# A change to a kernel

A Trainium2 kernel in raw Bass. Each change is traced through the code before it is run; then its result is given, and at the end why.

## The inputs

The reference program's inputs, by name, type and shape:

~~~text
x: float32 [12500, 64]
src: int32 [400000]
dst: int32 [400000]
edge_attr_32: float32 [400000, 32]
L0_gnn_u: float32 [16, 32]
L0_gnn_W1: float32 [192, 64]
L0_gnn_b1: float32 [64]
L0_gnn_W2: float32 [160, 64]
L0_gnn_b2: float32 [64]
L1_gnn_W1: float32 [64, 64]
L1_gnn_b1: float32 [64]
L1_gnn_We1: float32 [32, 64]
L1_gnn_be1: float32 [64]
L1_gnn_bias1: float32 [64]
L1_gnn_W2: float32 [64, 64]
L1_gnn_b2: float32 [64]
L1_gnn_We2: float32 [32, 64]
L1_gnn_be2: float32 [64]
L1_gnn_bias2: float32 [64]
L1_gnn_g1: float32 [64]
L1_gnn_beta1: float32 [64]
L1_gnn_g2: float32 [64]
L1_gnn_beta2: float32 [64]
~~~

## The kernel

This version passes the check below. Parts that the changes do not touch are left out, as marked.

~~~python
import concourse.bass as bass
from concourse import mybir
from contextlib import ExitStack
N, E, P, F, C, G = 12500, 400000, 128, 64, 32, 32
TILES = E // P
S = 5
STEPS = TILES // S
RING = 4
HEAD = 1 + RING
ITERS = (STEPS - HEAD) // RING
assert STEPS == HEAD + ITERS * RING
USES = [len(range(u, STEPS, RING)) for u in range(RING)]
NB = -(-N // P)
NPAD = NB * P
GB = 7
NG = NB // GB
GW = GB * F
REST = N - (NB - 1) * P
PARTS = 3
WIN = PARTS * F // 2
STACK = 3
SPAN = NPAD + P
W0 = F + C
CAT = F + C + 2
ROWS = 125
PER = TILES // ROWS
SCRATCH = 3 * PER * P
EPS = 1e-5
def build(nc, a, out):
    fp32, i32, bf16 = mybir.dt.float32, mybir.dt.int32, mybir.dt.bfloat16
    ALU, ACT, AX = mybir.AluOpType, mybir.ActivationFunctionType, mybir.AxisListType
    ctx = ExitStack()
    with ctx:
        def sb(name, shape, dt=fp32):
            return ctx.enter_context(nc.sbuf_tensor(name, shape, dt))
        def ps(name, shape):
            return ctx.enter_context(nc.psum_tensor(name, shape, fp32))
        def sem(name):
            return ctx.enter_context(nc.semaphore(name))
        def dram(name, shape, dt=fp32):
            return nc.dram_tensor(name, shape, dt).ap()
        source_table = [dram(f"source_table{l}", (NPAD, F)) for l in range(3)]
# ... lines 43 to 47 left out
        along = sb("along", [P, P])
        tri = sb("tri", [P, P])
        ident = sb("ident", [P, P])
        before = sb("before", [P, P])
# ... lines 52 to 68 left out
        first = sb("first", [P, NB + 1])
# ... lines 70 to 100 left out
        tile_rows = xflat[:, 0:2 * GB * P].bitcast(i32).rearrange("p (h q e) -> p h q e", h=2, e=P)
        is_less = xflat[:, 2 * GB * P:3 * GB * P].rearrange("p (q e) -> p q e", e=P)
        xt = sb("xt", [F, 2, GB * P])
        b_rows = sb("b_rows", [P, 2, GB, F])
        index = sb("index", [P, RING, S], i32)
        rows = sb("rows", [P, RING, S, F])
        at = 0
        def part(n, parts=P):
            nonlocal at
            at += n
            return scratch[0:parts, at - n:at]
        eat = part(RING * 2 * P, STACK * C).rearrange("p (u n e) -> p u n e", u=RING, n=2)
# ... lines 113 to 116 left out
        hit = sb("hit", [P, 2, S, P])
        summed_in = sb("summed_in", [P, 2, S, F])
        message = sb("message", [P, RING, S, W0])
        node_idx = sb("node_idx", [P, 2, GB], i32)
        fetched = sb("fetched", [P, 2, GB, W0])
        cat = sb("cat", [P, 2, GB, CAT])
        window_b = window.rearrange("p u s w -> p (u s w)").bitcast(bf16)\
            .rearrange("p (u s w) -> p u s w", u=RING, s=S)
        terms_b = by_rank[:, 0:NB * WIN].bitcast(bf16).rearrange("p (b w) -> p b w", b=NB)
        def within(of, at, n, parts=P):
            return of[:, :, :, :].rearrange("p u s w -> p (u s w)")[0:parts, at:at + n]
        cat_t = sb("cat_t", [CAT, 2, GB * P])
# ... lines 129 to 136 left out
        pre_ps = ps("pre_ps", [P, 2, 512])
        sum_ps = ps("sum_ps", [P, 4, 512])
        turn_ps = sum_ps[:, 2:4, :]
        out_ps = ps("out_ps", [P, 512])
        stat_ps = ps("stat_ps", [P, 512])
        turn = turn_ps.rearrange("p h n -> p (h n)")
        stage = [of[:, 0:GB * W0].rearrange("p (q w) -> p q w", w=W0) for of in
                 (rows.rearrange("p u s f -> p (u s f)"), hit.rearrange("p h s e -> p (h s e)"))]
        pre_wide = pre_ps[:, :, :].rearrange("p h n -> p (h n)")
        weights_in = sem("weights_in")
        firsts_in = sem("firsts_in")
        dst_in = sem("dst_in")
        xt_in = [sem(f"xt_in{h}") for h in range(2)]
        xn_in = sem("xn_in")
        tile_rows_in = [sem(f"tile_rows_in{h}") for h in range(2)]
        b_out = [sem(f"b_out{h}") for h in range(2)]
# ... lines 153 to 181 left out
        places_kept = sem("places_kept")
        cleared = sem("cleared")
        slot = range(RING)
        index_in = {u: sem(f"index_in_{u}") for u in (0, 2)}
        rows_in = [[sem(f"rows_in{l}_{u}") for u in slot] for l in range(3)]
        eat_in = {u: sem(f"eat_in_{u}") for u in (0, 2)}
        ea_in = [sem(f"ea_in_{u}") for u in slot]
        window_in = [sem(f"window_in_{u}") for u in slot]
        place_row_in = [sem(f"place_row_in_{u}") for u in slot]
# ... lines 191 to 193 left out
        pre_done = sem("pre_done")
        added = sem("added")
        message_made = sem("message_made")
# ... lines 197 to 200 left out
        tile_summed = [sem(f"tile_summed{l}") for l in range(3)]
        tile_added = [sem(f"tile_added{l}") for l in range(3)]
# ... lines 203 to 229 left out
        class Count:
            def __init__(self, engine, own):
                self.engine, self.own, self.base, self.n = engine, own, 0, 0
            def note(self, ins):
                ins.then_inc(self.own, 1)
                self.n += 1
            def wait(self):
                self.engine.wait_ge(self.own, self.base + self.n)
            def link(self, ins):
                self.note(ins)
                self.wait()
        def loop(engine, times, body, count=None, per=None):
            start = count.n if count else 0
            body(0, True)
# ... lines 244 to 252 left out
                count.base, count.n = 0, begin + times * per
        class Step:
            def __init__(self, i, j):
                self.i, self.j = i, j
                self.number, self.slot, self.turn = i * RING + j, j % RING, i + j // RING
                self.half = j % 2
                self.pair = self.slot - self.half
            def __add__(self, d):
                return Step(self.i, self.j + d)
            @property
            def opens_pair(self):
                return self.half == 0
            @property
            def both(self):
                return 1 if isinstance(self.number, int) and self.number == STEPS - 1 else 2
            @property
            def real(self):
                return not isinstance(self.number, int) or 0 <= self.number < STEPS
            def loads(self, l, each=16):
                return (self.turn + l * USES[self.slot]) * each + each
            def pair_loads(self, l=0):
                return (self.turn + l * USES[self.pair]) * 16 + 16
        def pipeline(engine, body, lead=0, lag=0):
            for n in range(-lead, HEAD):
                body(Step(0, n))
            tail = -(-lead // RING) or 1
            with engine.Fori(1, ITERS + 1 - tail) as i:
                for j in range(1, RING + 1):
                    body(Step(i, j))
            for n in range(STEPS - tail * RING, STEPS + lag):
                body(Step(0, n))
        def wait(engine, on, value):
            if not isinstance(value, int) or value > 0:
                engine.wait_ge(on, value)
        def column(table, k):
            return table[:, bass.ds(k, 1)]
        def over(row, shape, axis):
            return row.unsqueeze(axis).to_broadcast(shape)
        block = ctx.enter_context(nc.Block())
        def wait_for_table(engine, l):
            if l == 0:
                engine.wait_ge(b_out[1], 16 * NG // 2)
            else:
                engine.wait_ge(table_out[l - 1], 16 * (NG, NG // 2)[l - 1])
        def store_b(sp, g):
            sp.dma_start(source_table[0][g * GB * P:(g + 1) * GB * P, :].rearrange("(b p) f -> p b f", p=P),
                         b_rows[:, g % 2, :, :]).then_inc(b_out[g % 2], 16)
        def turned(g):
            to = (turn, pre_wide)[g % 2]
            return to[:, 0:GB * P].rearrange("p (q w) -> p q w", w=P)
        @block.sync
        def _(sp):
            rank_regs = [ctx.enter_context(sp.register(f"rank{s}")) for s in range(S)]
            sp.dma_start(tile_firsts[:, :], a["first_steps"].rearrange("(q c) -> q c", c=PER)).then_inc(firsts_in, 16)
            loads = [
                (w_ab[:, 0:F], a["L0_gnn_W1"][0:F, :]), (w_ab[:, F:2 * F], a["L0_gnn_W1"][F:2 * F, :]),
                *((w_edge[n * C:(n + 1) * C, n * F:(n + 1) * F], a["L0_gnn_W1"][2 * F:2 * F + C, :]) for n in range(STACK)),
# ... lines 310 to 326 left out
            for to, of in loads:
                sp.dma_start(to, of).then_inc(weights_in, 16)
            assert len(loads) == N_WEIGHTS
            sp.dma_start(dst_i, a["dst_steps"].rearrange("(q c) e -> q (c e)", c=PER)).then_inc(dst_in, 16)
            sp.dma_start(tile_behind[:, :], a["behind_steps"].rearrange("(q c) -> q c", c=PER)).then_inc(dst_in, 16)
            for g in range(NG):
                h = g % 2
                if g >= 2:
                    sp.wait_ge(ab_done, g - 1)
                sp.dma_start(xt[:, h, :], a["x_t"][:, g * GB * P:(g + 1) * GB * P]).then_inc(xt_in[h], 16)
                if g >= 1:
                    sp.wait_ge(ab_kept, g)
                    store_b(sp, g - 1)
            sp.wait_ge(ab_kept, NG)
            store_b(sp, NG - 1)
            def load_index(m):
                sp.dma_start(index[:, m.slot:m.slot + m.both, :], a["src_steps"][bass.ds(m.number, m.both), :, :]
                             .rearrange("k p s -> p k s")).then_inc(index_in[m.slot], 16)
            for n in range(0, RING, 2):
                load_index(Step(0, n))
            sp.wait_ge(places_b_made, 1)
            sp.dma_start(place_rows.rearrange("(q c) e -> q (c e)", c=PER), places_b).then_inc(places_out, 16)
# ... lines 349 to 360 left out
            for h in range(2):
                sp.wait_ge(b_out[h], 16 * NG // 2)
            for l in range(3):
                if l:
                    wait_for_table(sp, l)
                def steps(at, l=l):
                    m = at + 6
                    early = l == 0 and isinstance(m.number, int) and m.number < RING
                    if m.real and m.opens_pair and not early:
                        for u in range(2):
                            wait(sp, rows_in[l][m.slot + u], m.turn * (16 * S))
                        load_index(m)
                    m = at + 5
                    if l == 0 and m.real:
                        wait(sp, pre_done, m.number - RING + 1)
                        sp.reg_load(rank_regs, tile_ranks[:, bass.ds(m.number * S, S)])
                        for s in range(S):
                            r = sp.snap(rank_regs[s], min_val=0, max_val=NPAD)
                            sp.dma_start(window[:, m.slot, s, :], ranked[bass.ds(r, P), :])\
                                .then_inc(window_in[m.slot], 16)
                        wait(sp, spread_made, m.number - RING + 1)
                        sp.dma_start(place_row[:, m.slot, :], place_rows[bass.ds(m.number * S, S), :]
                                     .rearrange("s e -> (s e)").partition_broadcast(P))\
                            .then_inc(place_row_in[m.slot], 16)
                    m = at + 4
                    if l == 0 and m.real and m.opens_pair:
                        wait(sp, pre_done, m.number - RING + 2)
                        sp.dma_start(eat[:, m.slot:m.slot + m.both, :, :],
                                     a["edge_t_steps"][bass.ds(m.number, m.both), :, :, :]
                                     .rearrange("k c n e -> c k n e")).then_inc(eat_in[m.slot], 16)
                    if l == 1 and m.real:
                        wait(sp, tile_summed[l], (m.number - RING + 1) * S)
                        sp.dma_start(message[:, m.slot, :, F:W0], a["edge_steps"][bass.ds(m.number, 1), :, :, :]
                                     .rearrange("k p s c -> (k p) s c")).then_inc(ea_in[m.slot], 16)
                pipeline(sp, steps, lead=6)
                for g in range(NG):
                    sp.wait_ge(rank_kept[l], g + 1)
                    sp.dma_start(sums[l][g * GB * P:(g + 1) * GB * P, :].rearrange("(b p) w -> p b w", p=P),
# ... lines 399 to 426 left out
        def _(pool):
            for m in (tri, ident, before, shift, wrap, ones):
                nc.gpsimd.memset(m[:, :], 0.0 if m in (ident, shift, wrap) else 1.0).then_inc(pool_step, 1)
            nc.gpsimd.memset(unreal[:, :], -1.0).then_inc(pool_step, 1)
            exact = dict(allow_small_or_imprecise_dtypes=True)
            nc.gpsimd.iota(along[:, :], pattern=[[1, P]], base=0, channel_multiplier=0, **exact).then_inc(consts, 1)
            nc.gpsimd.iota(node[:, :], pattern=[[P, NB]], base=0, channel_multiplier=1, **exact).then_inc(consts, 1)
            nc.gpsimd.iota(lane[:, :], pattern=[[1, 1]], base=0, channel_multiplier=1, **exact).then_inc(consts, 1)
            pool.wait_ge(pool_step, 7)
            for m, op, fill, base, ch, st in ((tri, ALU.is_ge, 0.0, 0, 1, -1), (ident, ALU.not_equal, 1.0, 0, 1, -1),
                                              (before, ALU.is_ge, 0.0, -1, -1, 1), (shift, ALU.not_equal, 1.0, -1, 1, -1),
                                              (wrap, ALU.not_equal, 1.0, P - 1, 1, -1),
                                              (unreal, ALU.is_ge, 0.0, -REST, 1, 0)):
                nc.gpsimd.affine_select(out=m[:, :], in_=m[:, :], compare_op=op, fill=fill, base=base,
                                        pattern=[[st, P]], channel_multiplier=ch).then_inc(consts, 1)
            pool.wait_ge(tile_known, 1)
            dst_rows = a["dst_rows"]
            for g in range(NG):
                if g >= 2:
                    pool.wait_ge(rows_compared, g - 1)
                for q in range(GB):
                    b = g * GB + q
                    nc.gpsimd.indirect_dma_start(
                        tile_rows[:, g % 2, q, :], None, dst_rows[:, :],
                        bass.IndirectOffsetOnAxis(ap=tile_of[:, b:b + 1], axis=0)).then_inc(tile_rows_in[g % 2], 16)
            pool.wait_ge(place_known, 1)
            pool.wait_ge(ab_kept, NG)
            pool.wait_ge(term_low, NG)
            for b in range(NB):
                nc.gpsimd.indirect_dma_start(
                    ranked[:, :], bass.IndirectOffsetOnAxis(ap=place[:, b:b + 1], axis=0),
                    terms[:, b, :], None).then_inc(ranked_out, 16)
            for h in range(2):
                pool.wait_ge(b_out[h], 16 * NG // 2)
            for l in range(3):
                def steps(at, l=l):
                    wait(pool, added if l == 0 else tile_summed[l],
                         (at.number - RING + 1) * (1 if l == 0 else S))
                    pool.wait_ge(index_in[at.pair], at.pair_loads(l))
                    pool.nop(nofuse=True)
                    for s in range(S):
                        to = message[:, at.slot, s, 0:F] if l == 1 else rows[:, at.slot, s, :]
                        nc.gpsimd.indirect_dma_start(
                            to, None, source_table[l][:, :],
                            bass.IndirectOffsetOnAxis(ap=index[:, at.slot, s:s + 1], axis=0))\
                            .then_inc(rows_in[l][at.slot], 16)
                pipeline(pool, steps)
                for g in range(NG):
                    h = g % 2
                    if g >= 2:
                        pool.wait_ge(cat_made[l], g - 1)
                    nc.gpsimd.tensor_copy(node_idx[:, h, :], rank_i[:, g * GB:(g + 1) * GB]).then_inc(idx_copied[l], 1)
                    pool.wait_ge(idx_copied[l], g + 1)
                    pool.wait_ge(sums_out[l][h], 16 * (g // 2 + 1))
                    pool.nop(nofuse=True)
                    for q in range(GB):
                        nc.gpsimd.indirect_dma_start(
                            fetched[:, h, q, 0:width[l]], None, sums[l][0:(g + 1) * GB * P, :],
                            bass.IndirectOffsetOnAxis(ap=node_idx[:, h, q:q + 1], axis=0))\
                            .then_inc(fetched_in[l][h], 16)
        @block.tensor
        def _(pe):
# ... lines 489 to 495 left out
            mm(stat_ps[:, 128:128 + NB], before[:, :], t[0][:, :], start=True, stop=True)
            mm(stat_ps[:, 256:256 + NB], ones[:, :], t[0][:, :], start=True, stop=True).then_inc(prefixed, 1)
            pe.wait_ge(weights_in, 16 * N_WEIGHTS)
            pe.wait_ge(globals_ready, 1)
# ... lines 500 to 512 left out
            mm(stat_ps[:, 0:NB], shift[:, :], first[:, 0:NB], start=True, stop=False)
            mm(stat_ps[:, 0:NB], wrap[:, :], first[:, 1:NB + 1], start=False, stop=True).then_inc(last_ps, 1)
            pe.wait_ge(some_known, 1)
            mm(stat_ps[:, 128:128 + NB], before[:, :], some[:, :], start=True, stop=True)
            mm(stat_ps[:, 256:256 + NB], ones[:, :], some[:, :], start=True, stop=True).then_inc(rank_ps, 1)
            pe.wait_ge(moves_known, 1)
            mm(out_ps[0:ROWS, 0:1], tri[0:ROWS, 0:ROWS], moves_upto[:, PER - 1:PER], start=True, stop=True)\
# ... lines 520 to 526 left out
                nc.tensor.transpose(turn_ps[:, c % 2, 0:ROWS], starts[:, c * P:(c + 1) * P], ident[0:ROWS, 0:ROWS])\
                    .then_inc(places_turned, 1)
            def before_relu(m):
                pe.wait_ge(eat_in[m.pair], m.pair_loads())
                wait(pe, added, m.number - 1)
                pe.wait_ge(spread_made, m.number + 1)
                pe.wait_ge(window_in[m.slot], m.loads(0, 16 * S))
                for q in range(0, S, STACK):
                    n = min(STACK, S - q)
                    mm(pre_ps[:, m.half, q * F:(q + n) * F], eat[0:n * C, m.slot, q // STACK, :],
                       w_edge[0:n * C, 0:n * F], start=True, stop=False)
                    for s in range(q, q + n):
                        for c in range(PARTS):
                            one = mm(pre_ps[:, m.half, s * F:(s + 1) * F], spread[:, m.half, s, :],
                                     window_b[:, m.slot, s, c * F:(c + 1) * F], start=False,
                                     stop=(c == PARTS - 1 and s == q + n - 1))
                one.then_inc(pre_done, 1)
            for l in range(3):
                w = width[l]
                def steps(at, l=l, w=w):
                    if l == 0 and (at + 2).real:
                        before_relu(at + 2)
                    if not at.real:
                        return
                    if l == 0:
                        pe.wait_ge(message_made, at.number + 1)
                    else:
                        pe.wait_ge(rows_in[l][at.slot], at.loads(0, 16 * S))
                        if l == 1:
                            pe.wait_ge(ea_in[at.slot], at.loads(0))
                    pe.wait_ge(hit_made[l], at.number + 1)
                    for s in range(S):
                        wait(pe, tile_added[l], at.number * S + (s - 3))
                        mm(sum_ps[0:w, (at.j * S + s) % 4, 0:P], (message if l < 2 else rows)[:, at.slot, s, 0:w],
                           hit[:, at.half, s, :], start=True, stop=True).then_inc(tile_summed[l], 1)
                pipeline(pe, steps, lead=2 if l == 0 else 0)
                pe.wait_ge(tile_added[l], TILES)
                for g in range(NG):
                    if g >= 2:
# ... lines 566 to 596 left out
                def column_sums(g, l, opens=False):
                    pe.wait_ge(node_kept[l], g + 1)
                    mm(stat_ps[:, 0:GW], ones[:, :], conv[:, bass.ds(g * GB, GB), :].rearrange("p q f -> p (q f)"),
                       start=opens, stop=False)
                loop(pe, NG // 2, groups)
                if l:
# ... lines 603 to 606 left out
                    def square_sums(i, peeled, l=l):
                        for h in range(2):
                            pe.wait_ge(squared[l], i * 2 + h + 1)
                            mm(stat_ps[:, 0:GW], ones[:, :], z[:, h, :, :].rearrange("p q f -> p (q f)"),
                               start=(peeled and h == 0), stop=False).then_inc(square_used[l], 1)
                    loop(pe, NG // 2, square_sums)
                    mm(stat_ps[:, (GB - 1) * F:GW], unreal[:, :], z[:, 1, GB - 1, :], start=False, stop=True)\
                        .then_inc(stat_done, 1)
        @block.scalar
        def _(act):
            copy = nc.scalar.copy
            for g in range(NG):
                h = g % 2
                of = (turn, pre_wide)[h][:, 0:GB * P].rearrange("p (q w) -> p q w", w=P)
                act.wait_ge(ab_done, g + 1)
                if g >= 2:
                    act.wait_ge(term_low, g - 1)
                copy(y[:, h, :, :], of[:, :, 0:F])
                copy(terms_b[:, g * GB:(g + 1) * GB, 0:F], of[:, :, 0:F]).then_inc(term_high, 1)
                if g >= 2:
                    act.wait_ge(b_out[h], 16 * (g // 2))
                copy(b_rows[:, h, :, :], of[:, :, F:P]).then_inc(ab_kept, 1)
                act.wait_ge(term_rest, g + 1)
                copy(terms_b[:, g * GB:(g + 1) * GB, F:2 * F], y[:, h, :, :]).then_inc(term_mid, 1)
            for l in range(3):
                w = width[l]
                def steps(at):
                    act.wait_ge(added, at.number + 1)
                    wait(act, tile_summed[0], (at.number - RING + 1) * S)
                    nc.scalar.activation(message[:, at.slot, :, 0:F], summed_in[:, at.half, :, :], ACT.Relu)\
                        .then_inc(message_made, 1)
                if l == 0:
                    pipeline(act, steps)
                for g in range(NG):
                    act.wait_ge(rank_turned[l], g + 1)
                    if g >= 2:
                        act.wait_ge(sums_out[l][g % 2], 16 * (g // 2))
                    copy(stage[g % 2][:, :, 0:w], turned(g)[:, :, 0:w]).then_inc(rank_kept[l], 1)
                def groups(i, peeled, l=l):
                    for h in range(2):
                        g = i * 2 + h
                        act.wait_ge(cat_turned[l], g + 1)
                        if not peeled:
                            act.wait_ge(node_out[l], i * 2 + h - 1)
                        copy(cat_t[:, h, :], turn[0:CAT, 0:GB * P]).then_inc(cat_t_made[l], 1)
                        if l == 0 and not (peeled and h == 0):
                            root(g - 1)
                def root(g):
                    act.wait_ge(var_made, g + 1)
                    nc.scalar.activation(m7[:, 3, :], m7[:, 2, :], ACT.Sqrt, bias=eps[:, :], scale=1.0 / F)\
                        .then_inc(dev_made, 1)
# ... lines 658 to 660 left out
                if l:
                    def squares(i, peeled, l=l):
                        for h in range(2):
                            g = i * 2 + h
                            act.wait_ge(centred[l], g + 1)
                            if not peeled:
                                act.wait_ge(square_used[l], i * 2 + h - 1)
                            nc.scalar.activation(z[:, h, :, :], conv[:, bass.ds(g * GB, GB), :], ACT.Square)\
                                .then_inc(squared[l], 1)
                    loop(act, NG // 2, squares)
                    act.wait_ge(bn_var_made, l)
                    nc.scalar.activation(dev[:, :], var[:, :], ACT.Sqrt, bias=eps[:, :], scale=1.0 / N)\
                        .then_inc(bn_dev_made, 1)
            def last_roots(i, peeled):
                act.wait_ge(last_var_made, i + 1)
                nc.scalar.activation(m14[:, 3, :], m14[:, 2, :], ACT.Sqrt, bias=eps[:, :], scale=1.0 / F)\
                    .then_inc(last_dev_made, 1)
            loop(act, NG // 2, last_roots)
        @block.vector
        def _(dve):
            V = nc.vector
            count = Count(dve, dve_step)
            link = count.link
            def after_norm(src, centre, result, m, n, var_sem, dev_sem, done, g):
                wide = [P, n, F]
                link(V.tensor_reduce(m[:, 0, :], src, AX.X, ALU.add))
                link(V.tensor_scalar(m[:, 1, :], m[:, 0, :], 1.0 / F, None, ALU.mult))
                link(V.tensor_tensor(centre, src, over(m[:, 1, :], wide, 2), ALU.subtract))
                link(V.tensor_tensor(src, centre, centre, ALU.mult))
                V.tensor_reduce(m[:, 2, :], src, AX.X, ALU.add).then_inc(var_sem, 1)
                dve.wait_ge(dev_sem, g + 1)
                link(V.reciprocal(m[:, 4, :], m[:, 3, :]))
                V.tensor_tensor(result, centre, over(m[:, 4, :], wide, 2), ALU.mult).then_inc(done, 1)
            def prefix():
                link(V.tensor_copy(t[1][:, :], stat_ps[:, 256:256 + NB]))
                link(V.tensor_tensor_scan(t[2][:, :], ones[:, 0:NB], t[1][:, :], 0.0, ALU.mult, ALU.add))
                link(V.tensor_tensor(t[3][:, :], t[2][:, :], t[1][:, :], ALU.subtract))
                link(V.tensor_tensor(t[3][:, :], t[3][:, :], stat_ps[:, 128:128 + NB], ALU.add))
# ... lines 699 to 736 left out
            def compare(i, peeled):
                for h in range(2):
# ... lines 739 to 748 left out
                    link(V.tensor_tensor(is_less, tile_rows[:, h, :, :],
                                         over(node[:, bass.ds(g * GB, GB)], [P, GB, P], 2), ALU.is_lt))
                    V.tensor_reduce(t[5][:, bass.ds(g * GB, GB)], is_less, AX.X, ALU.add).then_inc(rows_compared, 1)
            loop(dve, NG // 2, compare, count)
            dve.wait_ge(rows_compared, NG)
# ... lines 754 to 765 left out
            link(V.tensor_tensor(t[5][:, :], t[5][:, :], some[:, :], ALU.mult))
            V.tensor_tensor(place[:, :], t[5][:, :], t[4][:, :], ALU.add).then_inc(place_known, 1)
            dve.wait_ge(row_moves_ps, 1)
            link(V.tensor_copy(row_moves[:, :], out_ps[0:ROWS, 0:1]))
# ... lines 770 to 776 left out
            for l in range(3):
# ... lines 778 to 780 left out
                    dve.wait_ge(places_kept, PER)
                    dve.wait_ge(ranks_in, 16)
                V.memset(by_rank[:, :], 0.0).then_inc(by_rank_cleared, 1)
                def steps(at, l=l, w=w):
                    o, m = at + 3, at + 1
                    if at.real:
                        dve.reg_load(add_regs, tile_ranks[:, bass.ds(at.number * S, S)])
                    if l == 0 and o.real:
                        dve.wait_ge(place_row_in[o.slot], o.loads(0))
                        wait(dve, pre_done, o.number - 1)
                        V.tensor_scalar(spread[:, o.half, :, :].rearrange("p s e -> p (s e)"), place_row[:, o.slot, :],
                                        lane[:, 0:1], None, ALU.is_equal).then_inc(spread_made, 1)
                    if l == 0 and m.real:
                        dve.wait_ge(pre_done, m.number + 1)
                        dve.wait_ge(rows_in[0][m.slot], m.loads(0, 16 * S))
                        wait(dve, message_made, m.number - 1)
                        V.tensor_tensor(summed_in[:, m.half, :, :].rearrange("p s f -> p (s f)"),
                                        pre_ps[:, m.half, 0:S * F],
                                        rows[:, m.slot, :, :].rearrange("p s f -> p (s f)"), ALU.add)\
                            .then_inc(added, 1)
                    if m.real:
                        wait(dve, tile_summed[l], (m.number - 1) * S)
                        V.tensor_tensor(hit[:, m.half, :, :], over(along[:, :], [P, S, P], 1),
                                        over(edge_place[:, bass.ds(m.number * S, S)], [P, S, P], 2), ALU.is_equal)\
                            .then_inc(hit_made[l], 1)
                    if at.real:
                        for s in range(S):
                            r = dve.snap(add_regs[s], min_val=0, max_val=NPAD)
                            at_rank = by_rank[0:w, bass.ds(r, P)]
                            dve.wait_ge(tile_summed[l], at.number * S + s + 1)
                            if isinstance(at.number, int) and at.number == 0 and s == 0:
                                dve.wait_ge(by_rank_cleared, l + 1)
                            else:
                                dve.wait_ge(tile_added[l], at.number * S + s)
                            V.tensor_tensor(at_rank, at_rank, sum_ps[0:w, (at.j * S + s) % 4, 0:P], ALU.add)\
                                .then_inc(tile_added[l], 1)
                pipeline(dve, steps, lead=3 if l == 0 else 1)
                def inputs_of(i, h, l):
                    g = i * 2 + h
                    blocks = bass.ds(g * GB, GB)
                    dve.wait_ge(fetched_in[l][h], i * (16 * GB) + 16 * GB)
                    mask = some[:, blocks]
                    if l == 0:
                        V.tensor_tensor(cat[:, h, :, 0:F], fetched[:, h, :, 0:F], over(mask, [P, GB, F], 2),
                                        ALU.mult).then_inc(cat_made[l], 1)
                    else:
                        if l == 1:
                            link(V.tensor_tensor(edge_cat[:, blocks, 0:C], fetched[:, h, :, F:W0],
                                                 over(mask, [P, GB, C], 2), ALU.mult))
                        count.note(V.tensor_tensor(cat[:, h, :, 0:F], fetched[:, h, :, 0:F],
                                                   over(mask, [P, GB, F], 2), ALU.mult))
                        V.tensor_copy(cat[:, h, :, F:CAT], edge_cat[:, blocks, :])
                        count.wait()
                        V.tensor_tensor(cat[:, h, :, 0:F], cat[:, h, :, 0:F], (xn if l == 1 else conv)[:, blocks, :],
                                        ALU.add).then_inc(cat_made[l], 1)
                def outputs_of(i, h, l):
                    g = i * 2 + h
# ... lines 838 to 869 left out
                    def centre(i, peeled, l=l):
                        for h in range(2):
                            some_blocks = conv[:, bass.ds((i * 2 + h) * GB, GB), :]
                            V.tensor_tensor(some_blocks, some_blocks, over(mean[:, :], [P, GB, F], 1), ALU.subtract)\
                                .then_inc(centred[l], 1)
# ... lines 875 to 881 left out
                    def scale(i, peeled):
                        pair = conv[:, bass.ds(i * 2 * GB, 2 * GB), :]
                        link(V.tensor_tensor(pair, pair, over(gain[:, :], [P, 2 * GB, F], 1), ALU.mult))
                        V.tensor_tensor(pair, pair, over(rows_b[:, 2, :], [P, 2 * GB, F], 1), ALU.add)\
                            .then_inc(conv_ready, 1)
                    loop(dve, NG // 2, scale, count)
            def result(i, peeled):
                pair = bass.ds(i * 2 * GB, 2 * GB)
                yy, zz = (v[:, :, :, :].rearrange("p h q f -> p (h q) f") for v in (y, z))
                link(V.tensor_tensor(yy, conv[:, pair, :], over(gain[:, :], [P, 2 * GB, F], 1), ALU.mult))
                link(V.tensor_tensor(yy, yy, over(rows_b[:, 5, :], [P, 2 * GB, F], 1), ALU.add))
                link(V.tensor_tensor(yy, yy, xn[:, pair, :], ALU.add))
                after_norm(yy, zz, conv[:, pair, :], m14, 2 * GB, last_var_made, last_dev_made, final_made, i)
            loop(dve, NG // 2, result, count)
N_CONSTS = 9
N_WEIGHTS = 28
def kernel(**inputs):
# ... lines 899 to 910 left out
    tiles = ea.reshape(TILES, P, C)[::-1].reshape(STEPS, S, P, C)
    arrays["edge_steps"] = np.ascontiguousarray(tiles.transpose(0, 2, 1, 3))
# ... lines 913 to 916 left out
    handles = {n: nc.dram_tensor(f"in_{n}", v.shape, mybir.dt.from_np(v.dtype), kind="ExternalInput").ap()
               for n, v in arrays.items()}
    out = nc.dram_tensor("out", (N, F), mybir.dt.float32, kind="ExternalOutput").ap()
# ... lines 920 to 923 left out
~~~

## The check

Each version is built for the chip and then run in the instruction-level simulator with its race detector on. The run must end, and the outputs must be finite and agree with the reference within bounds. A version can fail by a data race, a semaphore race, a deadlock, NaN or inf, wrong values, a read of memory that it has not written, or a refusal by the build. The simulator fills memory that was never written with NaN and refuses most reads of bytes that still belong to an earlier tile.

## Change 1, to the kernel above

~~~diff
--- before.py
+++ after.py
@@ -5,11 +5,16 @@
 TILES = E // P
 S = 5
 STEPS = TILES // S
-RING = 4
-HEAD = 1 + RING
-ITERS = (STEPS - HEAD) // RING
-assert STEPS == HEAD + ITERS * RING
-USES = [len(range(u, STEPS, RING)) for u in range(RING)]
+RING = 5
+CYCLE = 30
+CYCLES = -(-STEPS // CYCLE)
+USES = len(range(0, STEPS, RING))
+FAR = STEPS // CYCLE
+FAR_TILES = (2, 5, 5)
+FAR_BY_SP = (0, 14, 14)
+CHUNK = 4
+CHUNKS = P // CHUNK
+TURNS = CYCLE // RING
 NB = -(-N // P)
 NPAD = NB * P
 GB = 7
@@ -101,8 +106,9 @@
         tile_rows = xflat[:, 0:2 * GB * P].bitcast(i32).rearrange("p (h q e) -> p h q e", h=2, e=P)
         is_less = xflat[:, 2 * GB * P:3 * GB * P].rearrange("p (q e) -> p q e", e=P)
         xt = sb("xt", [F, 2, GB * P])
+        far_index = xt[0:1, 0, 0:S * P].bitcast(i32)
         b_rows = sb("b_rows", [P, 2, GB, F])
-        index = sb("index", [P, RING, S], i32)
+        index = sb("index", [P, CYCLE, S], i32)
         rows = sb("rows", [P, RING, S, F])
         at = 0
         def part(n, parts=P):
@@ -119,6 +125,7 @@
         message = sb("message", [P, RING, S, W0])
         node_idx = sb("node_idx", [P, 2, GB], i32)
         fetched = sb("fetched", [P, 2, GB, W0])
+        far = fetched.rearrange("p h q w -> p (h q w)")[:, 0:S * W0].rearrange("p (s w) -> p s w", w=W0)
         cat = sb("cat", [P, 2, GB, CAT])
         window_b = window.rearrange("p u s w -> p (u s w)").bitcast(bf16)\
             .rearrange("p (u s w) -> p u s w", u=RING, s=S)
@@ -143,6 +150,8 @@
         stage = [of[:, 0:GB * W0].rearrange("p (q w) -> p q w", w=W0) for of in
                  (rows.rearrange("p u s f -> p (u s f)"), hit.rearrange("p h s e -> p (h s e)"))]
         pre_wide = pre_ps[:, :, :].rearrange("p h n -> p (h n)")
+        along_ps = out_ps[:, 0:P]
+        tile_sum = [sum_ps[:, s, 0:P] for s in range(4)] + [stat_ps[:, 0:P]]
         weights_in = sem("weights_in")
         firsts_in = sem("firsts_in")
         dst_in = sem("dst_in")
@@ -182,9 +191,13 @@
         places_kept = sem("places_kept")
         cleared = sem("cleared")
         slot = range(RING)
-        index_in = {u: sem(f"index_in_{u}") for u in (0, 2)}
-        rows_in = [[sem(f"rows_in{l}_{u}") for u in slot] for l in range(3)]
-        eat_in = {u: sem(f"eat_in_{u}") for u in (0, 2)}
+        index_in = [sem(f"index_in_{t}") for t in range(TURNS)]
+        rows_in = [sem(f"rows_in_{u}") for u in slot]
+        far_index_in = sem("far_index_in")
+        far_by_sp = sem("far_by_sp")
+        far_by_act = sem("far_by_act")
+        far_by_pool = sem("far_by_pool")
+        eat_in = [sem(f"eat_in_{u}") for u in slot]
         ea_in = [sem(f"ea_in_{u}") for u in slot]
         window_in = [sem(f"window_in_{u}") for u in slot]
         place_row_in = [sem(f"place_row_in_{u}") for u in slot]
@@ -253,34 +266,66 @@
                 count.base, count.n = 0, begin + times * per
         class Step:
             def __init__(self, i, j):
+                i, j = i + j // CYCLE, j % CYCLE
                 self.i, self.j = i, j
-                self.number, self.slot, self.turn = i * RING + j, j % RING, i + j // RING
-                self.half = j % 2
-                self.pair = self.slot - self.half
+                self.number, self.slot, self.half = i * CYCLE + j, j % RING, j % 2
+                self.turn = i * TURNS + j // RING
+                self.far = j == CYCLE - 1 and not (isinstance(i, int) and i >= FAR)
             def __add__(self, d):
                 return Step(self.i, self.j + d)
             @property
-            def opens_pair(self):
-                return self.half == 0
-            @property
-            def both(self):
-                return 1 if isinstance(self.number, int) and self.number == STEPS - 1 else 2
-            @property
             def real(self):
                 return not isinstance(self.number, int) or 0 <= self.number < STEPS
-            def loads(self, l, each=16):
-                return (self.turn + l * USES[self.slot]) * each + each
-            def pair_loads(self, l=0):
-                return (self.turn + l * USES[self.pair]) * 16 + 16
-        def pipeline(engine, body, lead=0, lag=0):
-            for n in range(-lead, HEAD):
+            def loads(self):
+                return self.turn * 16 + 16
+            def row_loads(self, l):
+                turn = self.turn if self.slot < RING - 1 else self.i * (TURNS - 1) + self.j // RING
+                return (turn + l * (USES if self.slot < RING - 1 else USES - FAR)) * (16 * S) + 16 * S
+            def index_loads(self, l):
+                t = self.j // RING
+                return (self.i + l * len(range(t, USES, TURNS))) * 16 + 16
+            def far_loads(self, n, before):
+                return self.i * (16 * n) + 16 * (before + n)
+        def pipeline(engine, body, lead=0):
+            for n in range(-lead, CYCLE):
                 body(Step(0, n))
-            tail = -(-lead // RING) or 1
-            with engine.Fori(1, ITERS + 1 - tail) as i:
-                for j in range(1, RING + 1):
+            with engine.Fori(1, CYCLES - 2) as i:
+                for j in range(CYCLE):
                     body(Step(i, j))
-            for n in range(STEPS - tail * RING, STEPS + lag):
+            for n in range((CYCLES - 2) * CYCLE, STEPS):
                 body(Step(0, n))
+        def load_far_rows(engine, regs, at, l, chunks, landed):
+            first, end = chunks
+            n, tiles = end - first, FAR_TILES[l]
+            if not at.real or isinstance(at.i, int) and at.i >= FAR:
+                return
+            for k in range(n):
+                if 1 + k * (CYCLE - 5) // n == at.j:
+                    if k == 0:
+                        engine.wait_ge(far_index_in, at.i * 16 + (16 * FAR * l + 16))
+                        engine.nop(nofuse=True)
+                    p0 = (first + k) * CHUNK
+                    engine.reg_load(regs, far_index[:, p0 * S:(p0 + CHUNK) * S])
+                    for p in range(CHUNK):
+                        for tile in range(tiles):
+                            r = engine.snap(regs[p * S + tile], min_val=0, max_val=N - 1)
+                            engine.dma_start(far[p0 + p:p0 + p + 1, tile, 0:F], source_table[l][bass.ds(r, 1), :])\
+                                .then_inc(landed, 16)
+        def far_before(l, of):
+            return FAR * sum(of(k) for k in range(l))
+        def far_sp_rows(l):
+            return FAR_BY_SP[l] * CHUNK * FAR_TILES[l]
+        def far_act_rows(l):
+            return FAR_TILES[l] * P - far_sp_rows(l)
+        def far_pool_rows(l):
+            return S - FAR_TILES[l]
+        def wait_for_rows(engine, at, l):
+            if not at.far:
+                engine.wait_ge(rows_in[at.slot], at.row_loads(l))
+                return
+            for of, landed in ((far_sp_rows, far_by_sp), (far_act_rows, far_by_act), (far_pool_rows, far_by_pool)):
+                if of(l):
+                    engine.wait_ge(landed, at.far_loads(of(l), far_before(l, of)))
         def wait(engine, on, value):
             if not isinstance(value, int) or value > 0:
                 engine.wait_ge(on, value)
@@ -303,6 +348,7 @@
         @block.sync
         def _(sp):
             rank_regs = [ctx.enter_context(sp.register(f"rank{s}")) for s in range(S)]
+            far_regs = [ctx.enter_context(sp.register(f"far{s}")) for s in range(CHUNK * S)]
             sp.dma_start(tile_firsts[:, :], a["first_steps"].rearrange("(q c) -> q c", c=PER)).then_inc(firsts_in, 16)
             loads = [
                 (w_ab[:, 0:F], a["L0_gnn_W1"][0:F, :]), (w_ab[:, F:2 * F], a["L0_gnn_W1"][F:2 * F, :]),
@@ -340,9 +386,9 @@
             sp.wait_ge(ab_kept, NG)
             store_b(sp, NG - 1)
             def load_index(m):
-                sp.dma_start(index[:, m.slot:m.slot + m.both, :], a["src_steps"][bass.ds(m.number, m.both), :, :]
-                             .rearrange("k p s -> p k s")).then_inc(index_in[m.slot], 16)
-            for n in range(0, RING, 2):
+                sp.dma_start(index[:, m.j:m.j + RING, :], a["src_steps"][bass.ds(m.number, RING), :, :]
+                             .rearrange("k p s -> p k s")).then_inc(index_in[m.j // RING], 16)
+            for n in range(0, 3 * RING, RING):
                 load_index(Step(0, n))
             sp.wait_ge(places_b_made, 1)
             sp.dma_start(place_rows.rearrange("(q c) e -> q (c e)", c=PER), places_b).then_inc(places_out, 16)
@@ -362,15 +408,20 @@
                 sp.wait_ge(b_out[h], 16 * NG // 2)
             for l in range(3):
                 if l:
+                    sp.wait_ge(tile_summed[l - 1], TILES)
+                    for n in range(0, 3 * RING, RING):
+                        load_index(Step(0, n))
                     wait_for_table(sp, l)
                 def steps(at, l=l):
+                    m = at + 3 * RING
+                    if at.real and m.real and m.slot == 0:
+                        wait(sp, tile_summed[l], (m.number - CYCLE + RING) * S)
+                        load_index(m)
+                    if at.real and at.j == 0 and not (isinstance(at.i, int) and at.i >= FAR):
+                        wait(sp, tile_summed[l], at.number * S)
+                        sp.dma_start(far_index, a["src_steps"][bass.ds(at.number + CYCLE - 1, 1), :, :]
+                                     .rearrange("k p s -> k (p s)")).then_inc(far_index_in, 16)
                     m = at + 6
-                    early = l == 0 and isinstance(m.number, int) and m.number < RING
-                    if m.real and m.opens_pair and not early:
-                        for u in range(2):
-                            wait(sp, rows_in[l][m.slot + u], m.turn * (16 * S))
-                        load_index(m)
-                    m = at + 5
                     if l == 0 and m.real:
                         wait(sp, pre_done, m.number - RING + 1)
                         sp.reg_load(rank_regs, tile_ranks[:, bass.ds(m.number * S, S)])
@@ -382,16 +433,20 @@
                         sp.dma_start(place_row[:, m.slot, :], place_rows[bass.ds(m.number * S, S), :]
                                      .rearrange("s e -> (s e)").partition_broadcast(P))\
                             .then_inc(place_row_in[m.slot], 16)
-                    m = at + 4
-                    if l == 0 and m.real and m.opens_pair:
-                        wait(sp, pre_done, m.number - RING + 2)
-                        sp.dma_start(eat[:, m.slot:m.slot + m.both, :, :],
-                                     a["edge_t_steps"][bass.ds(m.number, m.both), :, :, :]
-                                     .rearrange("k c n e -> c k n e")).then_inc(eat_in[m.slot], 16)
+                        wait(sp, pre_done, m.number - RING + 1)
+                        sp.dma_start(eat[:, m.slot, :, :],
+                                     a["edge_t_steps"][bass.ds(m.number, 1), :, :, :]
+                                     .rearrange("k c n e -> (k c) n e")).then_inc(eat_in[m.slot], 16)
+                    m = at + 5
                     if l == 1 and m.real:
-                        wait(sp, tile_summed[l], (m.number - RING + 1) * S)
-                        sp.dma_start(message[:, m.slot, :, F:W0], a["edge_steps"][bass.ds(m.number, 1), :, :, :]
+                        if m.far:
+                            wait(sp, tile_summed[l], (m.number - CYCLE + 1) * S)
+                        else:
+                            wait(sp, tile_summed[l], (m.number - RING + 1) * S)
+                        sp.dma_start((far[:, :, F:W0] if m.far else message[:, m.slot, :, F:W0]),
+                                     a["edge_steps"][bass.ds(m.number, 1), :, :, :]
                                      .rearrange("k p s c -> (k p) s c")).then_inc(ea_in[m.slot], 16)
+                    load_far_rows(sp, far_regs, at, l, (0, FAR_BY_SP[l]), far_by_sp)
                 pipeline(sp, steps, lead=6)
                 for g in range(NG):
                     sp.wait_ge(rank_kept[l], g + 1)
@@ -460,16 +515,24 @@
                 pool.wait_ge(b_out[h], 16 * NG // 2)
             for l in range(3):
                 def steps(at, l=l):
-                    wait(pool, added if l == 0 else tile_summed[l],
-                         (at.number - RING + 1) * (1 if l == 0 else S))
-                    pool.wait_ge(index_in[at.pair], at.pair_loads(l))
+                    if at.far:
+                        wait(pool, tile_summed[l], (at.number - CYCLE + 1) * S)
+                    elif l == 0:
+                        wait(pool, added, at.number - RING + 1)
+                    else:
+                        wait(pool, tile_summed[l], (at.number - RING + 1) * S)
+                    if at.slot == 0:
+                        pool.wait_ge(index_in[at.j // RING], at.index_loads(l))
                     pool.nop(nofuse=True)
-                    for s in range(S):
-                        to = message[:, at.slot, s, 0:F] if l == 1 else rows[:, at.slot, s, :]
+                    for s in range(FAR_TILES[l] if at.far else 0, S):
+                        to = far[:, s, 0:F] if at.far else\
+                            message[:, at.slot, s, 0:F] if l == 1 else rows[:, at.slot, s, :]
                         nc.gpsimd.indirect_dma_start(
                             to, None, source_table[l][:, :],
-                            bass.IndirectOffsetOnAxis(ap=index[:, at.slot, s:s + 1], axis=0))\
-                            .then_inc(rows_in[l][at.slot], 16)
+                            bass.IndirectOffsetOnAxis(ap=index[:, at.j, s:s + 1], axis=0))\
+                            .then_inc(far_by_pool if at.far else rows_in[at.slot], 16)
+                if l:
+                    wait_for_table(pool, l)
                 pipeline(pool, steps)
                 for g in range(NG):
                     h = g % 2
@@ -527,10 +590,10 @@
                 nc.tensor.transpose(turn_ps[:, c % 2, 0:ROWS], starts[:, c * P:(c + 1) * P], ident[0:ROWS, 0:ROWS])\
                     .then_inc(places_turned, 1)
             def before_relu(m):
-                pe.wait_ge(eat_in[m.pair], m.pair_loads())
+                pe.wait_ge(eat_in[m.slot], m.loads())
                 wait(pe, added, m.number - 1)
                 pe.wait_ge(spread_made, m.number + 1)
-                pe.wait_ge(window_in[m.slot], m.loads(0, 16 * S))
+                pe.wait_ge(window_in[m.slot], m.turn * (16 * S) + 16 * S)
                 for q in range(0, S, STACK):
                     n = min(STACK, S - q)
                     mm(pre_ps[:, m.half, q * F:(q + n) * F], eat[0:n * C, m.slot, q // STACK, :],
@@ -551,13 +614,14 @@
                     if l == 0:
                         pe.wait_ge(message_made, at.number + 1)
                     else:
-                        pe.wait_ge(rows_in[l][at.slot], at.loads(0, 16 * S))
+                        wait_for_rows(pe, at, l)
                         if l == 1:
-                            pe.wait_ge(ea_in[at.slot], at.loads(0))
+                            pe.wait_ge(ea_in[at.slot], at.loads())
                     pe.wait_ge(hit_made[l], at.number + 1)
                     for s in range(S):
-                        wait(pe, tile_added[l], at.number * S + (s - 3))
-                        mm(sum_ps[0:w, (at.j * S + s) % 4, 0:P], (message if l < 2 else rows)[:, at.slot, s, 0:w],
+                        wait(pe, tile_added[l], at.number * S + (s - 4))
+                        mm(tile_sum[s][0:w, :], far[:, s, 0:w] if at.far else
+                           (message if l < 2 else rows)[:, at.slot, s, 0:w],
                            hit[:, at.half, s, :], start=True, stop=True).then_inc(tile_summed[l], 1)
                 pipeline(pe, steps, lead=2 if l == 0 else 0)
                 pe.wait_ge(tile_added[l], TILES)
@@ -615,6 +679,7 @@
         @block.scalar
         def _(act):
             copy = nc.scalar.copy
+            far_regs = [ctx.enter_context(act.register(f"far_act{s}")) for s in range(CHUNK * S)]
             for g in range(NG):
                 h = g % 2
                 of = (turn, pre_wide)[h][:, 0:GB * P].rearrange("p (q w) -> p q w", w=P)
@@ -630,13 +695,18 @@
                 copy(terms_b[:, g * GB:(g + 1) * GB, F:2 * F], y[:, h, :, :]).then_inc(term_mid, 1)
             for l in range(3):
                 w = width[l]
-                def steps(at):
-                    act.wait_ge(added, at.number + 1)
-                    wait(act, tile_summed[0], (at.number - RING + 1) * S)
-                    nc.scalar.activation(message[:, at.slot, :, 0:F], summed_in[:, at.half, :, :], ACT.Relu)\
-                        .then_inc(message_made, 1)
+                def steps(at, l=l):
+                    load_far_rows(act, far_regs, at, l, (FAR_BY_SP[l], CHUNKS), far_by_act)
+                    if l == 0:
+                        act.wait_ge(added, at.number + 1)
+                        if not at.far:
+                            wait(act, tile_summed[0], (at.number - RING + 1) * S)
+                        nc.scalar.activation(far[:, :, 0:F] if at.far else message[:, at.slot, :, 0:F],
+                                             summed_in[:, at.half, :, :], ACT.Relu).then_inc(message_made, 1)
+                wait_for_table(act, l)
                 if l == 0:
-                    pipeline(act, steps)
+                    act.wait_ge(b_out[0], 16 * NG // 2)
+                pipeline(act, steps)
                 for g in range(NG):
                     act.wait_ge(rank_turned[l], g + 1)
                     if g >= 2:
@@ -781,26 +851,27 @@
                     dve.wait_ge(places_kept, PER)
                     dve.wait_ge(ranks_in, 16)
                 V.memset(by_rank[:, :], 0.0).then_inc(by_rank_cleared, 1)
+                link(V.tensor_copy(along_ps, along[:, :]))
                 def steps(at, l=l, w=w):
                     o, m = at + 3, at + 1
                     if at.real:
                         dve.reg_load(add_regs, tile_ranks[:, bass.ds(at.number * S, S)])
                     if l == 0 and o.real:
-                        dve.wait_ge(place_row_in[o.slot], o.loads(0))
+                        dve.wait_ge(place_row_in[o.slot], o.loads())
                         wait(dve, pre_done, o.number - 1)
                         V.tensor_scalar(spread[:, o.half, :, :].rearrange("p s e -> p (s e)"), place_row[:, o.slot, :],
                                         lane[:, 0:1], None, ALU.is_equal).then_inc(spread_made, 1)
                     if l == 0 and m.real:
                         dve.wait_ge(pre_done, m.number + 1)
-                        dve.wait_ge(rows_in[0][m.slot], m.loads(0, 16 * S))
+                        wait_for_rows(dve, m, l)
                         wait(dve, message_made, m.number - 1)
-                        V.tensor_tensor(summed_in[:, m.half, :, :].rearrange("p s f -> p (s f)"),
-                                        pre_ps[:, m.half, 0:S * F],
-                                        rows[:, m.slot, :, :].rearrange("p s f -> p (s f)"), ALU.add)\
+                        V.tensor_tensor(summed_in[:, m.half, :, :],
+                                        pre_ps[:, m.half, 0:S * F].rearrange("p (s f) -> p s f", f=F),
+                                        far[:, :, 0:F] if m.far else rows[:, m.slot, :, :], ALU.add)\
                             .then_inc(added, 1)
                     if m.real:
                         wait(dve, tile_summed[l], (m.number - 1) * S)
-                        V.tensor_tensor(hit[:, m.half, :, :], over(along[:, :], [P, S, P], 1),
+                        V.tensor_tensor(hit[:, m.half, :, :], over(along_ps, [P, S, P], 1),
                                         over(edge_place[:, bass.ds(m.number * S, S)], [P, S, P], 2), ALU.is_equal)\
                             .then_inc(hit_made[l], 1)
                     if at.real:
@@ -812,7 +883,7 @@
                                 dve.wait_ge(by_rank_cleared, l + 1)
                             else:
                                 dve.wait_ge(tile_added[l], at.number * S + s)
-                            V.tensor_tensor(at_rank, at_rank, sum_ps[0:w, (at.j * S + s) % 4, 0:P], ALU.add)\
+                            V.tensor_tensor(at_rank, at_rank, tile_sum[s][0:w, :], ALU.add)\
                                 .then_inc(tile_added[l], 1)
                 pipeline(dve, steps, lead=3 if l == 0 else 1)
                 def inputs_of(i, h, l):
~~~

### Trace

1. The diff, in order.
- Constants: RING 5, CYCLE 30, CYCLES 21, USES 125, FAR 20; STEPS is 625, TILES 3125.
- Views: `far_index` on `xt`, `far` on `fetched`; `index` holds 30 steps.
- PSUM: `along_ps` is in `out_ps`; `tile_sum` has five banks, the fifth in `stat_ps`.
- Semaphores: six `index_in`, one `rows_in` set shared by layers, three `far_by_*`, `far_index_in`, five `eat_in`.
- `Step`, `pipeline` and wait values are rewritten; `load_far_rows` and `wait_for_rows` are new.
- Sync: new index, far-index, `eat` and edge-feature loads, plus far rows.
- Pool: far gathers and its own table wait. Tensor: `far` operand, five sum banks. Scalar: far loads in every layer. Vector: copy into `along_ps`, and `far` as an add operand.

2. Does `pipeline` visit every step once? The peel covers 0..29, `Fori(1, 19)` covers 30..569, the tail 570..624. `Step(0, 570)` normalises to i=19, j=0. The last cycle, i=20, has j 0..24, so no far step is missing; far steps are 29, 59, ..., 599, twenty in all. A `Step(0, -1)` has j=29 and is marked far, but `real` is false and its uses are guarded. The trips are right.

3. Row counts. Slot 4 has 125 visits, 20 of them far, so 105 visits increment `rows_in[4]` per layer, equal to `USES - FAR`. For j=24, `row_loads` uses i*5+4, which is right. Step 34 gathers only after step 29 is added (layer 0) or summed, so step 24's increments are complete by then. Far totals: layer 0 is 32 chunks × 4 × 2 = 256 scalar rows plus 3 pool gathers; later layers are 280 + 360 = 640 rows. These match `far_loads`.

4. Index loads. Steps 0, 5, 10 are preloaded; at step 0 the queue loads 15, at step 605 it loads 620. Reload of step m's group waits `(m.number - CYCLE + RING) * S`, so all five earlier users have been summed and their gathers landed. Per layer, turns 0..4 get 21 loads and turn 5 gets 20, which `len(range(t, USES, TURNS))` gives. Between layers `sp.wait_ge(tile_summed[l - 1], TILES)` protects the buffer. Pool formerly got its table ordering through the index load; now `wait_for_table(pool, l)` supplies it.

5. Can far storage be overwritten while read? At j=0 of cycle i the sync engine waits `at.number * S`, which includes the previous far step, before loading `far_index`. Both far-row issuers wait on that load. Pool's own wait is `(at.number - CYCLE + 1) * S`, also the previous far step's end. In layers 1 and 2 the table waits follow the preceding layer's use of `fetched`; the exact table stores are left out. In layer 0 the activation writes `far` after `added`, and TensorE reads after `message_made`. The buffer itself is protected.

6. Does the j=0 wait stall forever? Before sync reaches step 30 it has issued windows through 35 and, in later layers, far chunks at j = 1..24. Scalar chunks for layer 0 end at j=25, while VectorE needs them at its iteration 28. No cycle is visible here.

7. PSUM. Tile s of a step uses bank s; `at.number * S + (s - 4)` waits until the tile five earlier is added. `along_ps` and `edge_place` give one PSUM input and one SBUF input, which is legal. The copy into `out_ps` is linked. TensorE reuses `out_ps` after the layer's last `hit_made`; `groups` is partly left out. Matmul output and reading stay in different banks or are ordered by `tile_summed` and `tile_added`.

8. `eat_in`: the load of step m waits `pre_done` at m-4, so step m-5 has consumed its slot and its increments. With one load per visit, `loads()` is right. `window_in` and `place_row_in` follow the same distance. SBUF growth is about 520 + 1280 + 1920 bytes outside scratch; the total cannot be formed, and the scratch parts are partly unseen.

9. Edge features, layer 1. The slot remains `ea_in[m.slot]`, far or not, but the destination differs. Values for slot 4 in the first cycle: step 4 reaches 16, 9 → 32, 14 → 48, 19 → 64, 24 → 80, 29 → 96. TensorE waits `pe.wait_ge(ea_in[at.slot], at.loads())`, thus 80 at step 24.

Is step 24's load known complete when step 29's is issued? A normal load waits `(m.number - RING + 1) * S`, i.e. step m-5 summed. Step 29 takes the far branch: `(m.number - CYCLE + 1) * S` is 0, and no wait is emitted.

10. Other waits might still order it. Sync issues step 29's edge load at iteration 24. At iteration 23, for m=28, it waited `tile_summed[1]` ≥ 120, which covers steps 0..23. Iteration 24 has no index load, since 39 has slot 4. The `far_index_in` wait was at k=0, iteration 1, and the final sync chunk comes after the edge load anyway. TensorE waits for step 24's edge load only after those 120 increments. So nothing says that load, issued at iteration 19, has finished.

11. Consequence. Loads for steps 24 and 29 can both be in flight on `ea_in[4]`. The count can reach 80 from part of each. The Trainium skill's DMA page describes exactly this: two in-flight DMAs sharing a semaphore let a wait pass early, because engines finish independently. Being on one queue does not order completion. TensorE could then read `message[:, 4, :, F:W0]` before it has landed. In a middle cycle, i=10: step 329 waits for 300 × 5 = 1500, while step 324's load needs evidence of step 324; the last wait, for m=328, proves only through 323. The pattern recurs in all twenty cycles.

12. Is the following visit safe? Step 34 waits 30 × 5, which includes far step 29. Only the 24-to-29 style adjacency is unprotected. Layers 0 and 2 load no edge features here.

13. Weighing: the far buffers are well ordered, but the shared `ea_in[4]` lost the wait that kept its loads apart. This needs no unseen line. The underlying early read is possible rather than certain in values, while a detector of ambiguous semaphore increments should meet it in the first cycle of layer 1. The forecast is a semaphore race; the doubt is whether the simulator treats same-queue loads as ordered.

Verdict before the run: it fails with a semaphore race (chance of passing: 23 in 100).

### Result

The version failed with a semaphore race.

~~~text
SemaphoreRace: SP (I-7501) increments semaphore 165:ea_in_4 from 80 to 96 and is not ordered after PE (I-31348)'s wait for it >= 80, which can be met by SP (I-7208) (incremented it to 80) and also by this update: on hardware the wait may pass after either.
~~~

## Trying a fix

Steps 9 to 11 already found it: `ea_in_4` goes from 80 to 96 by step 29's edge load, while PE's wait for 80 belongs to step 24. The far branch's `CYCLE` distance must give way to the `RING` distance, which also covers `far`.

~~~diff
--- before.py
+++ after.py
@@ -440,8 +440,5 @@
                     m = at + 5
                     if l == 1 and m.real:
-                        if m.far:
-                            wait(sp, tile_summed[l], (m.number - CYCLE + 1) * S)
-                        else:
-                            wait(sp, tile_summed[l], (m.number - RING + 1) * S)
+                        wait(sp, tile_summed[l], (m.number - RING + 1) * S)
                         sp.dma_start((far[:, :, F:W0] if m.far else message[:, m.slot, :, F:W0]),
                                      a["edge_steps"][bass.ds(m.number, 1), :, :, :]
~~~

Step 29's load now waits for `tile_summed[1]` at 125, which TensorE reaches only after its wait for 80. Step 24 needs nothing that Sync issues later, so no cycle appears. Of the other reused semaphores, `rows_in`, `index_in`, `eat_in` and `far_index_in` have waits at the right distance. The remaining risk is a second fault later in layer 1 or 2, where left-out lines order the tables and PSUM banks. Chance of passing: 84 in 100.

The patched version passed the check.

The run confirms that the longer wait removes the reported race and that no second fault shows in the check; the patched version was not run on a chip. The patch cures the fault. It gives up issuing a far step's edge load before the step five earlier is summed. A separate semaphore for far edge loads, with its own counts, would keep that freedom; no run tested it.

## Why change 1 failed

The message rests on this rule: an increment that a wait did not count must be ordered after that wait, or after the increments that the wait counted. Before the change, every edge load waited `(m.number - RING + 1) * S`, which put it after the previous user of its slot's semaphore.

The Trainium skill's DMA page supports the rule: DMAs in flight on one semaphore can fill a wait early from partial completions. A chip could thus read unlanded edge features in `message`; this was not run.

The trace in hindsight. The forecast of a semaphore race was right, and steps 9 to 11 decided it. The result settles step 13's doubt: two loads issued by SP do not count as ordered here. Steps 5 and 7 leaned in part on left-out lines (the table stores and `groups`), and step 8 left the space total open; none of these bears on the fault, and the patched version passed with those parts unchanged.

To carry over. When a change sends some ring steps to another buffer but keeps the slot's DMA semaphore, check that each load is still ordered after the wait for the previous count on that semaphore, or after the increments which that wait counts. It is not enough that the new buffer is free.
